# Reciprocal softmax sums spread by DMA through DRAM instead of widened, transposed and copied on chip; DMA-queue program reordered by step

A Trainium2 kernel in raw Bass, reviewed for correctness before it was run.

## The reference

~~~python
import numpy as np
import jax
import jax.numpy as jnp
def _softmax(x, axis=-1):
    return jax.nn.softmax(x, axis=axis)
def _gelu(x):
    return jax.nn.gelu(x, approximate=True)
def _silu(x):
    return jax.nn.silu(x)
def _sigmoid(x):
    return jax.nn.sigmoid(x)
def _layernorm(x, axis=-1, eps=1e-05):
    m = jnp.mean(x, axis=axis, keepdims=True)
    v = jnp.var(x, axis=axis, keepdims=True)
    return (x - m) / jnp.sqrt(v + eps)
def _scatter_add(tgt, idx, src, axis=0):
    return tgt.at[idx].add(src)
def _segment_sum(src, seg, n):
    return jax.ops.segment_sum(src, seg, n)
kernel_name = 'mk_xattn_seq_d2_seqx_r4_68965a'
def setup_inputs(seed: int=0):
    np.random.seed(seed)
    _w = jnp.asarray
    def _rec_inputs():
        import jax
        import jax.numpy as jnp
        _rk = jax.random.key(seed)
        x = -0.000929 + 1 * jax.random.normal(jax.random.fold_in(_rk, 1), (8, 256, 256), jnp.float32)
        _lenS = 256 - jax.random.randint(jax.random.fold_in(_rk, 7), (8,), 0, max(1, 256 // 4) + 1, jnp.int32)
        _lenS2 = 120 - jax.random.randint(jax.random.fold_in(_rk, 8), (8,), 0, max(1, 120 // 4) + 1, jnp.int32)
        _ctx_768P = jax.random.normal(jax.random.fold_in(_rk, 11), (8, 16, 192), jnp.float32)
        _ctx_768c = jax.random.dirichlet(jax.random.fold_in(_rk, 511), 0.3 * jnp.ones((16,), jnp.float32), (8, 120))
        _ctx_768t = jnp.einsum('bsk,bkd->bsd', _ctx_768c, _ctx_768P)
        _ctx_768t = _ctx_768t * jax.lax.rsqrt(jnp.mean(jnp.square(_ctx_768t)) + 1e-12) * 0.953939
        ctx_768 = -5.15168e-05 + 0.999825 * (_ctx_768t + 0.3 * jax.random.normal(jax.random.fold_in(_rk, 611), (8, 120, 192), jnp.float32))
        return (x, ctx_768)
    x, ctx_768 = _rec_inputs()
    def _L0_xattn_setup():
        import jax, jax.numpy as jnp
        import numpy as np
        LN_EPS = 1e-05
        def _ln(x, g, b):
            m = jnp.mean(x, axis=-1, keepdims=True)
            v = jnp.mean((x - m) ** 2, axis=-1, keepdims=True)
            return (x - m) / jnp.sqrt(v + LN_EPS) * g + b
        key = jax.random.key(seed)
        ks = jax.random.split(key, 8)
        B, N, S, D, T = (16, 64, 512, 256, 192)
        def xavier(k, shape):
            fan_in, fan_out = shape
            lim = (6.0 / (fan_in + fan_out)) ** 0.5
            return jax.random.uniform(k, shape, minval=-lim, maxval=lim, dtype=jnp.float32)
        return {'prev_states': jax.random.normal(ks[0], (B, N, D), dtype=jnp.float32), 'input_tokens': jax.random.normal(ks[1], (B, S, T), dtype=jnp.float32), 'W_proj': xavier(ks[2], (T, D)), 'b_proj': jnp.zeros((D,), jnp.float32), 'g_state': jnp.ones((D,), jnp.float32), 'beta_state': jnp.zeros((D,), jnp.float32), 'g_input': jnp.ones((D,), jnp.float32), 'beta_input': jnp.zeros((D,), jnp.float32), 'g_out': jnp.ones((D,), jnp.float32), 'beta_out': jnp.zeros((D,), jnp.float32), 'W_u': xavier(ks[3], (2 * D, D)), 'b_u': jnp.full((D,), -1.0, jnp.float32), 'W_r': xavier(ks[4], (2 * D, D)), 'b_r': jnp.zeros((D,), jnp.float32), 'W_n': xavier(ks[5], (2 * D, D)), 'b_n': jnp.zeros((D,), jnp.float32)}
    _L0_xattn_all = _L0_xattn_setup()
    _L0_xattn_in = {k: v for k, v in _L0_xattn_all.items() if k in ('W_proj', 'b_proj', 'g_state', 'beta_state', 'g_input', 'beta_input', 'g_out', 'beta_out', 'W_u', 'b_u', 'W_r', 'b_r', 'W_n', 'b_n')}
    del _L0_xattn_all
    def _L1_xattn_setup():
        import jax, jax.numpy as jnp
        import numpy as np
        EPS = 1e-05
        HEADS = 16
        D_HEAD = 64
        SCALE = D_HEAD ** (-0.5)
        def layernorm(x, g, b):
            m = jnp.mean(x, axis=-1, keepdims=True)
            v = jnp.var(x, axis=-1, keepdims=True)
            return (x - m) * jax.lax.rsqrt(v + EPS) * g + b
        def attention(x, ctx, Wq, Wk, Wv, Wo, bo):
            b, n, _ = x.shape
            m = ctx.shape[1]
            q = (x @ Wq).reshape(b, n, HEADS, D_HEAD)
            k = (ctx @ Wk).reshape(b, m, HEADS, D_HEAD)
            v = (ctx @ Wv).reshape(b, m, HEADS, D_HEAD)
            sim = jnp.einsum('bihd,bjhd->bhij', q, k) * SCALE
            attn = jax.nn.softmax(sim, axis=-1)
            out = jnp.einsum('bhij,bjhd->bihd', attn, v).reshape(b, n, HEADS * D_HEAD)
            return out @ Wo + bo
        key = jax.random.key(seed)
        ks = jax.random.split(key, 16)
        dim, ctx_dim, inner = (256, 192, HEADS * D_HEAD)
        ff_inner = 4 * dim
        s = lambda k, *sh: jax.random.normal(k, sh, jnp.float32) * 0.02
        return {'x': jax.random.normal(ks[0], (2, 512, dim), jnp.float32), 'context': jax.random.normal(ks[1], (2, 77, ctx_dim), jnp.float32), 'ln1_g': jnp.ones((dim,), jnp.float32), 'ln1_b': jnp.zeros((dim,), jnp.float32), 'a1_Wq': s(ks[2], dim, inner), 'a1_Wk': s(ks[3], dim, inner), 'a1_Wv': s(ks[4], dim, inner), 'a1_Wo': s(ks[5], inner, dim), 'a1_bo': jnp.zeros((dim,), jnp.float32), 'ln2_g': jnp.ones((dim,), jnp.float32), 'ln2_b': jnp.zeros((dim,), jnp.float32), 'a2_Wq': s(ks[6], dim, inner), 'a2_Wk': s(ks[7], ctx_dim, inner), 'a2_Wv': s(ks[8], ctx_dim, inner), 'a2_Wo': s(ks[9], inner, dim), 'a2_bo': jnp.zeros((dim,), jnp.float32), 'ln3_g': jnp.ones((dim,), jnp.float32), 'ln3_b': jnp.zeros((dim,), jnp.float32), 'ff_Wp': s(ks[10], dim, 2 * ff_inner), 'ff_bp': jnp.zeros((2 * ff_inner,), jnp.float32), 'ff_Wo': s(ks[11], ff_inner, dim), 'ff_bo': jnp.zeros((dim,), jnp.float32)}
    _L1_xattn_all = _L1_xattn_setup()
    _L1_xattn_in = {k: v for k, v in _L1_xattn_all.items() if k in ('ln1_g', 'ln1_b', 'a1_Wq', 'a1_Wk', 'a1_Wv', 'a1_Wo', 'a1_bo', 'ln2_g', 'ln2_b', 'a2_Wq', 'a2_Wk', 'a2_Wv', 'a2_Wo', 'a2_bo', 'ln3_g', 'ln3_b', 'ff_Wp', 'ff_bp', 'ff_Wo', 'ff_bo')}
    del _L1_xattn_all
    return {'x': x, 'ctx_768': ctx_768, 'L0_xattn_W_proj': _L0_xattn_in['W_proj'], 'L0_xattn_b_proj': _L0_xattn_in['b_proj'], 'L0_xattn_g_state': _L0_xattn_in['g_state'], 'L0_xattn_beta_state': _L0_xattn_in['beta_state'], 'L0_xattn_g_input': _L0_xattn_in['g_input'], 'L0_xattn_beta_input': _L0_xattn_in['beta_input'], 'L0_xattn_g_out': _L0_xattn_in['g_out'], 'L0_xattn_beta_out': _L0_xattn_in['beta_out'], 'L0_xattn_W_u': _L0_xattn_in['W_u'], 'L0_xattn_b_u': _L0_xattn_in['b_u'], 'L0_xattn_W_r': _L0_xattn_in['W_r'], 'L0_xattn_b_r': _L0_xattn_in['b_r'], 'L0_xattn_W_n': _L0_xattn_in['W_n'], 'L0_xattn_b_n': _L0_xattn_in['b_n'], 'L1_xattn_ln1_g': _L1_xattn_in['ln1_g'], 'L1_xattn_ln1_b': _L1_xattn_in['ln1_b'], 'L1_xattn_a1_Wq': _L1_xattn_in['a1_Wq'], 'L1_xattn_a1_Wk': _L1_xattn_in['a1_Wk'], 'L1_xattn_a1_Wv': _L1_xattn_in['a1_Wv'], 'L1_xattn_a1_Wo': _L1_xattn_in['a1_Wo'], 'L1_xattn_a1_bo': _L1_xattn_in['a1_bo'], 'L1_xattn_ln2_g': _L1_xattn_in['ln2_g'], 'L1_xattn_ln2_b': _L1_xattn_in['ln2_b'], 'L1_xattn_a2_Wq': _L1_xattn_in['a2_Wq'], 'L1_xattn_a2_Wk': _L1_xattn_in['a2_Wk'], 'L1_xattn_a2_Wv': _L1_xattn_in['a2_Wv'], 'L1_xattn_a2_Wo': _L1_xattn_in['a2_Wo'], 'L1_xattn_a2_bo': _L1_xattn_in['a2_bo'], 'L1_xattn_ln3_g': _L1_xattn_in['ln3_g'], 'L1_xattn_ln3_b': _L1_xattn_in['ln3_b'], 'L1_xattn_ff_Wp': _L1_xattn_in['ff_Wp'], 'L1_xattn_ff_bp': _L1_xattn_in['ff_bp'], 'L1_xattn_ff_Wo': _L1_xattn_in['ff_Wo'], 'L1_xattn_ff_bo': _L1_xattn_in['ff_bo']}
def reference(x, ctx_768, L0_xattn_W_proj, L0_xattn_b_proj, L0_xattn_g_state, L0_xattn_beta_state, L0_xattn_g_input, L0_xattn_beta_input, L0_xattn_g_out, L0_xattn_beta_out, L0_xattn_W_u, L0_xattn_b_u, L0_xattn_W_r, L0_xattn_b_r, L0_xattn_W_n, L0_xattn_b_n, L1_xattn_ln1_g, L1_xattn_ln1_b, L1_xattn_a1_Wq, L1_xattn_a1_Wk, L1_xattn_a1_Wv, L1_xattn_a1_Wo, L1_xattn_a1_bo, L1_xattn_ln2_g, L1_xattn_ln2_b, L1_xattn_a2_Wq, L1_xattn_a2_Wk, L1_xattn_a2_Wv, L1_xattn_a2_Wo, L1_xattn_a2_bo, L1_xattn_ln3_g, L1_xattn_ln3_b, L1_xattn_ff_Wp, L1_xattn_ff_bp, L1_xattn_ff_Wo, L1_xattn_ff_bo):
    import jax
    import jax.numpy as jnp
    def _L0_xattn_ref(prev_states, input_tokens, W_proj, b_proj, g_state, beta_state, g_input, beta_input, g_out, beta_out, W_u, b_u, W_r, b_r, W_n, b_n):
        import jax, jax.numpy as jnp
        import numpy as np
        LN_EPS = 1e-05
        def _ln(x, g, b):
            m = jnp.mean(x, axis=-1, keepdims=True)
            v = jnp.mean((x - m) ** 2, axis=-1, keepdims=True)
            return (x - m) / jnp.sqrt(v + LN_EPS) * g + b
        D = prev_states.shape[-1]
        tok = input_tokens @ W_proj + b_proj
        scores = jnp.einsum('bnd,bsd->bns', prev_states, tok) / jnp.sqrt(jnp.float32(D))
        attn = jax.nn.softmax(scores, axis=-1)
        routed = jnp.einsum('bns,bsd->bnd', attn, tok)
        ps_n = _ln(prev_states, g_state, beta_state)
        in_n = _ln(routed, g_input, beta_input)
        concat = jnp.concatenate([ps_n, in_n], axis=-1)
        u = jax.nn.sigmoid(concat @ W_u + b_u)
        r = jax.nn.sigmoid(concat @ W_r + b_r)
        reset_in = jnp.concatenate([r * ps_n, in_n], axis=-1)
        cand = jnp.tanh(reset_in @ W_n + b_n)
        new_state = (1.0 - u) * prev_states + u * cand
        return _ln(new_state, g_out, beta_out)
    def _L1_xattn_ref(x, context, ln1_g, ln1_b, a1_Wq, a1_Wk, a1_Wv, a1_Wo, a1_bo, ln2_g, ln2_b, a2_Wq, a2_Wk, a2_Wv, a2_Wo, a2_bo, ln3_g, ln3_b, ff_Wp, ff_bp, ff_Wo, ff_bo):
        import jax, jax.numpy as jnp
        import numpy as np
        EPS = 1e-05
        HEADS = 16
        D_HEAD = 64
        SCALE = D_HEAD ** (-0.5)
        def layernorm(x, g, b):
            m = jnp.mean(x, axis=-1, keepdims=True)
            v = jnp.var(x, axis=-1, keepdims=True)
            return (x - m) * jax.lax.rsqrt(v + EPS) * g + b
        def attention(x, ctx, Wq, Wk, Wv, Wo, bo):
            b, n, _ = x.shape
            m = ctx.shape[1]
            q = (x @ Wq).reshape(b, n, HEADS, D_HEAD)
            k = (ctx @ Wk).reshape(b, m, HEADS, D_HEAD)
            v = (ctx @ Wv).reshape(b, m, HEADS, D_HEAD)
            sim = jnp.einsum('bihd,bjhd->bhij', q, k) * SCALE
            attn = jax.nn.softmax(sim, axis=-1)
            out = jnp.einsum('bhij,bjhd->bihd', attn, v).reshape(b, n, HEADS * D_HEAD)
            return out @ Wo + bo
        h = layernorm(x, ln1_g, ln1_b)
        x = attention(h, h, a1_Wq, a1_Wk, a1_Wv, a1_Wo, a1_bo) + x
        h = layernorm(x, ln2_g, ln2_b)
        x = attention(h, context, a2_Wq, a2_Wk, a2_Wv, a2_Wo, a2_bo) + x
        h = layernorm(x, ln3_g, ln3_b)
        p = h @ ff_Wp + ff_bp
        u, gate = jnp.split(p, 2, axis=-1)
        ff = u * jax.nn.gelu(gate, approximate=False) @ ff_Wo + ff_bo
        return ff + x
    x = _L0_xattn_ref(x, ctx_768, L0_xattn_W_proj, L0_xattn_b_proj, L0_xattn_g_state, L0_xattn_beta_state, L0_xattn_g_input, L0_xattn_beta_input, L0_xattn_g_out, L0_xattn_beta_out, L0_xattn_W_u, L0_xattn_b_u, L0_xattn_W_r, L0_xattn_b_r, L0_xattn_W_n, L0_xattn_b_n)
    x = _L1_xattn_ref(x, ctx_768, L1_xattn_ln1_g, L1_xattn_ln1_b, L1_xattn_a1_Wq, L1_xattn_a1_Wk, L1_xattn_a1_Wv, L1_xattn_a1_Wo, L1_xattn_a1_bo, L1_xattn_ln2_g, L1_xattn_ln2_b, L1_xattn_a2_Wq, L1_xattn_a2_Wk, L1_xattn_a2_Wv, L1_xattn_a2_Wo, L1_xattn_a2_bo, L1_xattn_ln3_g, L1_xattn_ln3_b, L1_xattn_ff_Wp, L1_xattn_ff_bp, L1_xattn_ff_Wo, L1_xattn_ff_bo)
    return x
_drawn_inputs = setup_inputs
def setup_inputs(seed=0):
    import zlib
    import numpy as np
    out = dict(_drawn_inputs(seed))
    spreads = {'L0_xattn_b_proj': (0.0, 0.1),
     'L0_xattn_g_state': (1.0, 0.2),
     'L0_xattn_beta_state': (0.0, 0.277),
     'L0_xattn_g_input': (1.0, 0.2),
     'L0_xattn_beta_input': (0.0, 0.1),
     'L0_xattn_g_out': (1.0, 0.2),
     'L0_xattn_beta_out': (0.0, 0.1),
     'L0_xattn_b_u': (-1.0, 0.2),
     'L0_xattn_b_r': (0.0, 0.8),
     'L0_xattn_b_n': (0.0, 0.1),
     'L1_xattn_ln1_g': (1.0, 0.6),
     'L1_xattn_ln1_b': (0.0, 0.399),
     'L1_xattn_a1_bo': (0.0, 0.1),
     'L1_xattn_ln2_g': (1.0, 0.6),
     'L1_xattn_ln2_b': (0.0, 0.8),
     'L1_xattn_a2_bo': (0.0, 0.1),
     'L1_xattn_ln3_g': (1.0, 0.6),
     'L1_xattn_ln3_b': (0.0, 0.8),
     'L1_xattn_ff_bp': (0.0, 0.508),
     'L1_xattn_ff_bo': (0.0, 0.1)}
    factors = {'L1_xattn_a1_Wq': 8.0, 'L1_xattn_a1_Wk': 8.0, 'L1_xattn_a2_Wq': 8.0, 'L1_xattn_a2_Wk': 8.0}
    for name, (base, spread) in spreads.items():
        noise = np.random.default_rng([zlib.crc32(name.encode()), seed]).standard_normal(out[name].shape)
        drawn = base * np.exp(spread * noise) if base else spread * noise
        out[name] = jnp.asarray(drawn.astype(out[name].dtype))
    for name, factor in factors.items():
        out[name] = (out[name] * factor).astype(out[name].dtype)
    return out
~~~

## The kernel before

This version passed the check below.

Parts that the change does not touch are left out, as marked.

~~~python
from collections import namedtuple
from contextlib import ExitStack
import concourse.bass as bass
from concourse import mybir
F32 = mybir.dt.float32
F32R = mybir.dt.float32r
ALU = mybir.AluOpType
ACT = mybir.ActivationFunctionType
AX = mybir.AxisListType
B, S, D = 8, 256, 256
SC, DC = 120, 192
HEADS, DH = 16, 64
PAIRS = HEADS // 2
FF = 1024
KT = D // 128
NT = S // 128
EPS = 1e-5
L0B = 2
L0T = L0B * NT
CH = 1024
STAGES = 4
RC = DC - 128
VW = 3 * DH
PCOLS = ["L0_xattn_g_state", "L0_xattn_beta_state", "L0_xattn_g_input", "L0_xattn_beta_input",
# ... lines 25 to 27 left out
NPC = KT * len(PCOLS) + 2 * FF // 128
ROWS = ["L0_xattn_b_proj", "L0_xattn_g_out", "L0_xattn_beta_out", "L1_xattn_a1_bo", "L1_xattn_a2_bo", "L1_xattn_ff_bo"]
WSETS = [["L0_xattn_W_proj", "L0_xattn_W_r", "L0_xattn_W_u", "L0_xattn_W_n"],
# ... lines 31 to 33 left out
KTILES = {"L0_xattn_W_proj": 2, "L0_xattn_W_r": 4, "L0_xattn_W_u": 4, "L0_xattn_W_n": 4,
# ... lines 35 to 37 left out
NCOL = {w: D if w.startswith("L0") or w.endswith("Wo") else 2 * FF if w.endswith("Wp") else HEADS * DH for w in KTILES}
WIDTH = {w: KTILES[w] * NCOL[w] for w in KTILES}
WCHUNKS = [-(-sum(WIDTH[w] for w in ws) // CH) for ws in WSETS]
HALF = CH // 2
AT = {"L0_xattn_W_proj": 0, "L0_xattn_W_r": 512, "L0_xattn_W_u": 1536, "L0_xattn_W_n": 2560,
# ... lines 43 to 58 left out
FIRST = Unit(((0, 0, D, 0, False), (0, D, D, D, True), (0, 2 * D, HALF, HALF, False)), 0, CH, 0, False)
UNITS = [FIRST] + [whole(0, c, c * CH) for c in range(1, 4)] \
# ... lines 61 to 68 left out
FFN = Phase(3, 0, "L1_xattn_ln3_g", "L1_xattn_ln3_b", "L1_xattn_ff_bo", "L1_xattn_ff_Wo")
STEPS = 2 * B * PAIRS
# ... lines 71 to 86 left out
def build(nc, x, ctx_p, weights, params, rows, ident_in, x1_dram, x2_dram, x3_dram, out):
    es = ExitStack()
    with es:
        def sb(name, shape, dt=F32, where=es):
            return where.enter_context(nc.sbuf_tensor(name, shape, dt))
        def sem(name):
            return es.enter_context(nc.semaphore(name))
        WH = sb("w_hi", [128, 8 * CH], F32R)
        WL = sb("w_lo", [128, 8 * CH], F32R)
# ... lines 96 to 160 left out
        with ExitStack() as l1:
# ... lines 162 to 167 left out
            xo = sb("x_out", [128, NT, D], where=l1)
            with ExitStack() as att:
                qkh = sb("qkT_hi", [128, PAIRS, 2, S], F32R, where=att)
                qkl = sb("qkT_lo", [128, PAIRS, 2, S], F32R, where=att)
                vh = sb("v_hi", [128, NT, PAIRS * VW], F32R, where=att)
                vl = sb("v_lo", [128, NT, PAIRS * VW], F32R, where=att)
                p = sb("p", [128, 2, 2, NT * S], where=att)
                pTh = sb("pT_hi", [128, 2, 2, NT * S], F32R, where=att)
                pTl = sb("pT_lo", [128, 2, 2, NT * S], F32R, where=att)
                negmax = sb("negmax", [128, 2, NT, 2], where=att)
                expsum = sb("expsum", [128, 2, NT, 2], where=att)
                rs = sb("rsum", [128, 2, NT * 2], where=att)
                rsw = sb("rsum_wide", [128, 2, NT, 2 * DH], where=att)
                rT = sb("rsumT", [128, S], where=att)
                of = sb("oT", [128, S], where=att)
                oh = sb("oT_hi", [128, PAIRS, S], F32R, where=att)
                ol = sb("oT_lo", [128, PAIRS, S], F32R, where=att)
                cin = sb("ctx_in", [SC, D], where=att)
                ch = sb("cT_hi", [128, KT, SC], F32R, where=att)
                cl = sb("cT_lo", [128, SC], F32R, where=att)
            kdh = qkh[:, :, 1, 0:2 * SC]
            kdl = qkl[:, :, 1, 0:2 * SC]
            gl = p[:, 0, 0, :].rearrange("p (a n) -> p a n", a=2)
            fu = p[:, 0, 1, :].rearrange("p (a n) -> p a n", a=2)
            fh = qkh[:, :, 0, :]
            fl = qkl[:, :, 0, :]
        bank = [es.enter_context(nc.psum_tensor(f"bank{i}", [128, 512], F32)) for i in range(8)]
# ... lines 195 to 200 left out
        w_hi_ready = sem("w_hi_ready")
        w_ready = sem("w_ready")
        z = {n: sem("l0_" + n) for n in (
            "x_in0", "x_in1", "c_in0", "c_in1", "rows_in", "xT", "cT", "xT_full", "xT_hi", "xT_split", "cT_hi", "cT_split", "stats",
            "rstd", "xhat", "tokT", "tok", "tokT_hi", "tokT_split", "tok_full", "tok_hi", "tok_split", "scores",
            "negmax", "exp", "pT", "pT_hi", "pT_split", "routed", "rstats", "rrstd", "rhat", "psT", "ps_full",
            "ps_hi", "ps_split", "inT", "in_full", "in_hi", "in_split", "gate_r", "tanh_r", "rps", "rps_hi",
            "rps_split", "gate_u", "tanh_u", "kept", "gate_n", "cand", "new_step", "new", "new_tok", "ostats", "orstd",
            "ohat", "scaled", "out", "stored")}
        y = {n: sem("l1_" + n) for n in (
            "in", "xb", "stats", "rstd", "xhat", "hT", "h_full", "h_hi", "h_split", "out", "stored", "c_in", "cT",
            "cT_hi", "cT_lo", "qk", "qk_hi", "qk_lo", "v", "v_hi", "v_lo", "scores", "negmax", "exp", "rsum",
            "rsum_wide", "pT", "pT_hi", "pT_lo", "o", "rT_copied", "o_norm", "o_hi", "o_lo", "wo", "up", "gelu", "glu",
            "f_hi", "f_lo", "down")}
        NI = B // L0B
        def wcols(name, kt, lo_col, n):
            a = AT[name] + kt * NCOL[name] + lo_col
            return WH[:, a:a + n], WL[:, a:a + n]
        def load_weights(sp, first, last):
            for n in range(first, last):
                if n >= STAGES:
                    sp.wait_ge(w_ready, n - STAGES + 1)
                for c, col, width, at, twice in UNITS[n].src:
                    dst, src, done = stage[:, n % STAGES, at:at + width], weights[c][:, col:col + width], staged[n % STAGES]
                    if twice:
                        sp.dma_start(dst[0:RC, :], src[0:RC, :]).then_inc(done, 16)
                        sp.dma_start(dst[RC:2 * RC, :], src[0:RC, :]).then_inc(done, 16)
                    else:
# ... lines 229 to 233 left out
        def weights_hi(act, n):
            act.wait_ge(staged[n % STAGES], staged_until(n))
            src, dst = stage[:, n % STAGES, :].rearrange("p (a n) -> p a n", a=2), unit_of(WH, n)
            if UNITS[n].scaled:
                nc.scalar.mul(dst, src, DH ** -0.5).then_inc(w_hi_ready, 1)
            else:
                nc.scalar.copy(dst, src).then_inc(w_hi_ready, 1)
        def weights_lo(dve, n):
            dve.wait_ge(staged[n % STAGES], staged_until(n))
            dve.wait_ge(w_hi_ready, n + 1)
            src, dst, hi = stage[:, n % STAGES, :].rearrange("p (a n) -> p a n", a=2), unit_of(WL, n), unit_of(WH, n).bitcast(F32)
            if UNITS[n].scaled:
                nc.vector.scalar_tensor_tensor(out=dst, in0=src, scalar=DH ** -0.5, in1=hi,
                                               op0=ALU.mult, op1=ALU.subtract).then_inc(w_ready, 1)
            else:
                nc.vector.tensor_tensor(dst, src, hi, ALU.subtract).then_inc(w_ready, 1)
# ... lines 250 to 288 left out
        def _(sp):
# ... lines 290 to 307 left out
            load_c(0)
            sp.dma_start(ident[:, :], ident_in).then_inc(consts_in, 16)
            load_x(0)
            sp.dma_start(pp[:, :], params).then_inc(consts_in, 16)
            load_weights(sp, 0, 1)
            for i in range(len(ROWS)):
                sp.dma_start(row(ROWS[i]), rows[i:i + 1, :].partition_broadcast(128)).then_inc(z["rows_in"], 16)
            load_weights(sp, 1, STAGES)
            load_x(1)
            load_c(1)
            load_weights(sp, STAGES, 12 - STAGES)
            load_x(2)
            load_c(2)
            load_x(3)
            load_c(3)
            load_weights(sp, 12 - STAGES, 12)
            for it in range(NI):
                store_first(it)
            sp.wait_ge(z["stored"], 16 * (NI + 1))
            source = (x1_dram, x2_dram, x3_dram)
            result = (x2_dram, x3_dram, out)
            def load(b):
                if b >= 1:
                    sp.wait_ge(y["xb"], b)
                    sp.wait_ge(y["xhat"], b * NT)
                if b >= B:
                    sp.wait_ge(y["stored"], 16 * (b - B + 2))
                sp.dma_start(xin[:, :, :], batches(source[b // B], b % B, 1)).then_inc(y["in"], 16)
            def load_context(b):
                if b > B:
                    sp.wait_ge(y["cT"], b - B)
                csrc = ctx_p[bass.ds(b - B, 1), :, :].rearrange("b s d -> (b s) d")
                sp.dma_start(cin[:, 0:DC], csrc[:, 0:DC]).then_inc(y["c_in"], 16)
                sp.dma_start(cin[:, DC:D], csrc[:, 128:DC]).then_inc(y["c_in"], 16)
            def store(b):
                sp.wait_ge(y["out"], b + 1)
                sp.dma_start(batches(result[b // B], b % B, 1), xo[:, :, :]).then_inc(y["stored"], 16)
            load(0)
            load_context(B)
            load(1)
            load(2)
            for b in range(3 * B):
                if b + 3 < 3 * B:
                    load(b + 3)
                store(b)
                if B < b + 3 < 2 * B:
                    load_context(b + 3)
                if b == 0:
                    load_weights(sp, 12, 16)
                if b == 6:
                    load_weights(sp, 16, 20)
                if b == 8:
                    load_weights(sp, 20, 24)
                if b == 14:
                    load_weights(sp, 24, 26)
            sp.wait_ge(y["stored"], 16 * (3 * B + 1))
        @block.gpsimd
        def _(pool):
            nc.gpsimd.memset(neg_half[:, :], -0.5).then_inc(neg_half_ready, 1)
            pool.wait_ge(neg_half_ready, 1)
            def scale_and_shift(inv, var, shift, nm, stats, done, it):
                pool.wait_ge(stats, it + 1)
                nc.gpsimd.tensor_tensor(inv[:, :], var[:, :], neg_half[:, :], ALU.pow).then_inc(done, 1)
                pool.wait_ge(done, 2 * it + 1)
                nc.gpsimd.tensor_tensor(shift[:, :], nm[:, :], inv[:, :], ALU.mult).then_inc(done, 1)
            def state_scale(it):
                scale_and_shift(rstdx, vx, nmrx, negmx, z["stats"], z["rstd"], it)
            def full_xT(it):
                pool.wait_ge(z["xT_split"], it + 1)
                if it >= 2:
                    pool.wait_ge(z["kept"], it - 1)
                nc.gpsimd.tensor_tensor(xTf[:, it % 2, :, :], xTh[:, :, :].bitcast(F32), xTl[:, :, :].bitcast(F32),
                                        ALU.add).then_inc(z["xT_full"], 1)
            def gain_out(it):
                pool.wait_ge(z["ohat"], it + 1)
                if it == 0:
                    pool.wait_ge(z["rows_in"], 16 * len(ROWS))
                nc.gpsimd.tensor_tensor(x1o[:, :, :], x1o[:, :, :],
                                        row("L0_xattn_g_out").unsqueeze(1).broadcast_to([128, L0T, D]),
                                        ALU.mult).then_inc(z["scaled"], 1)
                pool.wait_ge(z["scaled"], it + 1)
                nc.gpsimd.tensor_tensor(x1o[:, :, :], x1o[:, :, :],
                                        row("L0_xattn_beta_out").unsqueeze(1).broadcast_to([128, L0T, D]),
                                        ALU.add).then_inc(z["out"], 1)
            def out_scale(it):
# ... lines 393 to 412 left out
            gain_out(NI - 1)
            nc.gpsimd.memset(ones[:, :], 1.0).then_inc(neg_half_ready, 1)
            pool.wait_ge(neg_half_ready, 2)
            def inverse_std(b):
                pool.wait_ge(y["stats"], (b + 1) * 3 * NT)
                nc.gpsimd.tensor_tensor(rstd[:, 0:NT], mv[:, 0:NT, 1], neg_half[:, 0:NT], ALU.pow
                                        ).then_inc(y["rstd"], 1)
            def add_bias(b):
                pool.wait_ge(y["in"], (b + 1) * 16)
                if b >= 2:
                    pool.wait_ge(y["out"], b - 1)
                nc.gpsimd.tensor_tensor(xb[:, b % 2, :, :], xin[:, :, :],
                                        row(phase_of(b).bias).unsqueeze(1).broadcast_to([128, NT, D]),
                                        ALU.add).then_inc(y["xb"], 1)
            def widen_sums(G):
                pool.wait_ge(y["rsum"], G + 1)
                nc.gpsimd.tensor_tensor(rsw[:, G % 2, :, :].rearrange("p t (e d) -> p (t e) d", e=2),
                                        rs[:, G % 2, :].unsqueeze(2).broadcast_to([128, NT * 2, DH]),
                                        ones[:, :].rearrange("p (n d) -> p n d", d=DH), ALU.mult
                                        ).then_inc(y["rsum_wide"], 1)
            def split_o(G):
                pool.wait_ge(y["o_norm"], G + 1)
                nc.gpsimd.tensor_tensor(oh[:, G % PAIRS, :], of[:, :], ones[:, :], ALU.mult).then_inc(y["o_hi"], 1)
                pool.wait_ge(y["o_hi"], G + 1)
                nc.gpsimd.tensor_tensor(ol[:, G % PAIRS, :], of[:, :], oh[:, G % PAIRS, :].bitcast(F32),
                                        ALU.subtract).then_inc(y["o_lo"], 1)
            def step(G):
                b, i = divmod(G, PAIRS)
                widen_sums(G)
                if i == 0:
                    inverse_std(b + 1)
                if i == 3:
                    add_bias(b + 1)
                if G >= 1:
                    split_o(G - 1)
            inverse_std(0)
            add_bias(0)
            for G in range(STEPS):
                step(G)
            for b in range(2 * B, 3 * B):
                if b == 2 * B:
                    split_o(STEPS - 1)
                if b + 1 < 3 * B:
                    inverse_std(b + 1)
                    add_bias(b + 1)
        @block.scalar
        def _(act):
# ... lines 460 to 463 left out
            def hi_xT(it):
# ... lines 465 to 467 left out
                for kt in range(KT):
                    nc.scalar.copy(xTh[:, kt, :], bank[(5, 0)[kt]][:, :]).then_inc(z["xT_hi"], 1)
            def hi_context(it):
                act.wait_ge(z["cT"], it + 1)
                nc.scalar.copy(cTh[:, :, :], first_c()).then_inc(z["cT_hi"], 1)
            def hi_tokensT(it):
                act.wait_ge(z["tokT"], it + 1)
# ... lines 475 to 478 left out
            def hi_tokens(it):
                act.wait_ge(z["tok_full"], it + 1)
                nc.scalar.copy(tkh[:, :, :], tkf[:, :, :]).then_inc(z["tok_hi"], 1)
            def exp_first(it):
                act.wait_ge(z["negmax"], 2 * (it + 1))
# ... lines 484 to 487 left out
            def hi_pT(it):
                act.wait_ge(z["pT"], it + 1)
                nc.scalar.copy(pTh0[:, :], bank[2][0:SC, :]).then_inc(z["pT_hi"], 1)
            def state_gains(it):
                act.wait_ge(z["psT"], it + 1)
# ... lines 493 to 496 left out
                for kt in range(KT):
                    act.wait_ge(z["ps_full"], KT * it + kt + 1)
                    nc.scalar.copy(psh[:, kt, :], psf[:, kt, :]).then_inc(z["ps_hi"], 1)
            def routed_gains(it):
                act.wait_ge(z["inT"], it + 1)
# ... lines 502 to 505 left out
                for kt in range(KT):
                    act.wait_ge(z["in_full"], KT * it + kt + 1)
                    nc.scalar.copy(inh[:, kt, :], inf[:, kt, :]).then_inc(z["in_hi"], 1)
            def normalise_state(it):
                act.wait_ge(z["rstd"], 2 * (it + 1))
# ... lines 511 to 584 left out
            def prepare(b):
                act.wait_ge(y["h_full"], (b + 1) * KT)
                nc.scalar.copy(hh[:, b % 2, :, :], hf[:, :, :]).then_inc(y["h_hi"], 1)
            def round_context(b):
                act.wait_ge(y["cT"], b - B + 1)
                nc.scalar.copy(ch[:, :, :], c_src()).then_inc(y["cT_hi"], 1)
            def softmax_pair(G):
                cols = cols_of(G)
                for e in range(2):
                    act.wait_ge(y["negmax"], 2 * G + e + 1)
                    for t in range(NT):
                        last = nc.scalar.activation(p[:, G % 2, e, t * cols:(t + 1) * cols],
                                                    scores_at(G, e, t), ACT.Exp,
                                                    bias=negmax[:, G % 2, t, e:e + 1],
                                                    accum_out=expsum[:, G % 2, t, e:e + 1])
                    last.then_inc(y["exp"], 1)
            def round_pT(G):
                r, n = (128, NT * S) if cols_of(G) == S else (SC, S)
                for e in range(2):
                    act.wait_ge(y["pT"], 2 * G + e + 1)
                    nc.scalar.copy(pTh[0:r, G % 2, e, 0:n], bank[4 + e][0:r, 0:n]).then_inc(y["pT_hi"], 1)
            def copy_rT(G):
                act.wait_ge(y["o"], G + 1)
                nc.scalar.copy(rT[:, :], bank[6][:, S:2 * S]).then_inc(y["rT_copied"], 1)
            def round_self(b, g):
                act.wait_ge(y["qk"], products_until(b, g))
                nc.scalar.copy(qkh[:, g, :, :], qk_src()).then_inc(y["qk_hi"], 1)
            def round_keys(b, c):
                act.wait_ge(y["qk"], key_product(b, c))
                for e in range(2):
                    last = nc.scalar.copy(k_dst(kdh, c, e), k_src(b, c, e))
                last.then_inc(y["qk_hi"], 1)
            def round_queries(b, c):
                act.wait_ge(y["qk"], query_product(b, c))
                nc.scalar.copy(qkh[:, 2 * c:2 * c + 2, 0, :], q_src(b, c)).then_inc(y["qk_hi"], 1)
            def round_values(b, c):
                act.wait_ge(y["v"], value_product(b, c))
                nc.scalar.copy(v_dst(vh, b, c), v_src(b, c)).then_inc(y["v_hi"], 1)
            def step_self(G):
                b, i = divmod(G, PAIRS)
                turn = b == B - 1
                if i == 4:
# ... lines 627 to 642 left out
                elif not turn:
                    round_self(b + 1, i - 5)
                elif i == 5:
                    round_keys(B, 0)
                elif i == 6:
                    round_queries(B, 1)
                if b == 0 and i in (0, 2, 4):
                    weights_hi(act, 9 + i // 2)
                if turn and i <= 2:
                    weights_hi(act, 12 + i)
                if turn and i >= 5:
                    weights_hi(act, 10 + i)
                if G >= 1:
                    copy_rT(G - 1)
            def step_cross(G):
                b, i = divmod(G, PAIRS)
                more = b + 1 < 2 * B
                if i == 4 and more:
                    round_context(b + 1)
                if i == 5 and more:
                    round_keys(b + 1, 0)
                if i == 6 and more:
                    round_values(b + 1, 0)
                round_pT(G)
                if G + 1 < STEPS:
                    softmax_pair(G + 1)
                if i == 3:
                    prepare(b + 1)
                if i == 0:
                    round_keys(b, 1)
                if i in (1, 2):
                    round_queries(b, i + 1)
                if i == 3:
                    round_values(b, 1)
                if i in (5, 6) and more:
                    round_queries(b + 1, i - 5)
                if b == B and i in (3, 4):
                    act.wait_ge(y["wo"], B)
                    weights_hi(act, 15 + i)
                if not more and i >= 3:
                    weights_hi(act, 17 + i)
                copy_rT(G - 1)
            def feed_forward(b):
                it = b - 2 * B
                for j in range(FF // 128):
                    act.wait_ge(y["up"], it * 8 + j + 1)
                    if 8 * it + j >= 2:
                        act.wait_ge(y["glu"], it * 8 + j - 1)
                    nc.scalar.activation(gl[:, j % 2, :], bank[j % 4][:, S:2 * S], ACT.Gelu,
                                         bias=pp[:, NPC - 8 + j:NPC - 7 + j]).then_inc(y["gelu"], 1)
                    if j >= 1:
                        round_f(it, j - 1)
                    if j == 1 and it == 0:
                        copy_rT(STEPS - 1)
                        weights_hi(act, 25)
                round_f(it, FF // 128 - 1)
                if b + 1 < 3 * B:
                    prepare(b + 1)
            def round_f(it, j):
                act.wait_ge(y["glu"], it * 8 + j + 1)
                if it >= 1:
                    act.wait_ge(y["down"], 8 * (it - 1) + j + 1)
                nc.scalar.copy(fh[:, j, :], fu[:, j % 2, :]).then_inc(y["f_hi"], 1)
            act.wait_ge(z["out"], NI)
            weights_hi(act, 8)
            round_context(B)
# ... lines 709 to 714 left out
            round_self(0, 2)
            for G in range(STEPS // 2):
                step_self(G)
            for G in range(STEPS // 2, STEPS):
                step_cross(G)
            for b in range(2 * B, 3 * B):
                feed_forward(b)
        @block.vector
        def _(dve):
# ... lines 724 to 734 left out
            def normalise(dst, src, stat, inv, n, done):
                for t in range(n):
                    nc.vector.tensor_scalar(dst(t), src(t), stat[:, t, 0:1], inv[:, t:t + 1],
                                            ALU.subtract, ALU.mult).then_inc(done, 1)
            steps = 0
            def moments(src, dst):
# ... lines 741 to 787 left out
            def max_first(it):
# ... lines 789 to 791 left out
                dve.wait_ge(z["negmax"], 2 * it + 1)
                nc.vector.tensor_scalar(nms0[:, :], nm0[:, :], D ** -0.5, None, ALU.mult).then_inc(z["negmax"], 1)
            def lo_pT(it):
                dve.wait_ge(z["pT_hi"], it + 1)
                nc.vector.tensor_tensor(pTl0[:, :], bank[2][0:SC, :], pTh0[:, :].bitcast(F32),
                                        ALU.subtract).then_inc(z["pT_split"], 1)
# ... lines 798 to 827 left out
            def first_layer(it):
# ... lines 829 to 838 left out
                for m in range(KT):
                    dve.wait_ge(z["tanh_r"], it * KT + m + 1)
                    nc.vector.scalar_tensor_tensor(out=tr[:, m, :], in0=tr[:, m, :], scalar=1.0, in1=psf[:, m, :],
                                                   op0=ALU.add, op1=ALU.mult).then_inc(z["rps"], 1)
                if front:
                    lo_tokens(it + 1)
# ... lines 845 to 868 left out
                for m in range(KT):
                    dve.wait_ge(z["cand"], it * KT + m + 1)
                    nc.vector.scalar_tensor_tensor(out=cand[:, m, :], in0=tu[:, m, :], scalar=1.0, in1=cand[:, m, :],
                                                   op0=ALU.add, op1=ALU.mult).then_inc(z["new_step"], 1)
                    steps += 1
                    dve.wait_ge(z["new_step"], steps)
# ... lines 875 to 900 left out
            def prepare_full(b, bk):
                dve.wait_ge(y["hT"], b + 1)
                for kt in range(KT):
                    nc.vector.tensor_scalar(hf[:, kt, :], bank[bk][:, kt * S:(kt + 1) * S],
                                            pcol(phase_of(b).gamma, kt), pcol(phase_of(b).beta, kt), ALU.mult, ALU.add
                                            ).then_inc(y["h_full"], 1)
            def prepare_lo(b):
# ... lines 908 to 918 left out
                    for e in range(2):
                        nc.vector.tensor_reduce(negmax[:, G % 2, :, e],
                                                score_bank(G, e)[:, :].rearrange("p (t n) -> p t n", t=NT),
                                                AX.X, ALU.max, negate=True).then_inc(y["negmax"], 1)
                else:
                    nc.vector.tensor_reduce(
                        negmax[:, G % 2, :, :],
                        score_bank(G, 0)[:, :].rearrange("p (t n) -> p t n", t=NT)[:, :, 0:2 * SC]
                        .rearrange("p t (e n) -> p t e n", e=2), AX.X, ALU.max, negate=True
                    ).then_inc(y["negmax"], 2)
            def inverse_sums(G):
                dve.wait_ge(y["exp"], 2 * G + 2)
                nc.vector.reciprocal(rs[:, G % 2, :], expsum[:, G % 2, :, :].rearrange("p t e -> p (t e)")
                                     ).then_inc(y["rsum"], 1)
            def pT_low(G):
                r, n = (128, NT * S) if cols_of(G) == S else (SC, S)
                for e in range(2):
                    dve.wait_ge(y["pT_hi"], 2 * G + e + 1)
                    nc.vector.tensor_tensor(pTl[0:r, G % 2, e, 0:n], bank[4 + e][0:r, 0:n],
                                            pTh[0:r, G % 2, e, 0:n].bitcast(F32),
                                            ALU.subtract).then_inc(y["pT_lo"], 1)
            def normalise_o(G):
                dve.wait_ge(y["rT_copied"], G + 1)
                if G >= 1:
                    dve.wait_ge(y["o_lo"], G)
                nc.vector.tensor_tensor(of[:, :], bank[6][:, 0:S], rT[:, :], ALU.mult).then_inc(y["o_norm"], 1)
            def residual(b):
                dve.wait_ge(y["xb"], b + 1)
                dve.wait_ge(y["stored"], 16 * (b + 1))
                if b < 2 * B:
                    dve.wait_ge(y["wo"], b + 1)
                else:
                    dve.wait_ge(y["down"], 8 * (b - 2 * B + 1))
                for t in range(NT):
                    acc = bank[7][:, t * D:(t + 1) * D] if b < 2 * B else bank[7 - t][:, 0:D]
                    last = nc.vector.tensor_tensor(xo[:, t, :], acc, xb[:, b % 2, t, :], ALU.add)
                last.then_inc(y["out"], 1)
            def self_low(b, g):
# ... lines 957 to 974 left out
            def step_self(G):
                b, i = divmod(G, PAIRS)
                turn = b == B - 1
                inverse_sums(G)
# ... lines 979 to 1067 left out
            def feed_forward(b):
                it = b - 2 * B
                for j in range(FF // 128):
                    dve.wait_ge(y["gelu"], it * 8 + j + 1)
                    if 8 * it + j >= 2:
                        dve.wait_ge(y["f_lo"], it * 8 + j - 1)
                    nc.vector.scalar_tensor_tensor(out=fu[:, j % 2, :], in0=bank[j % 4][:, 0:S],
                                                   scalar=pp[:, NPC - 16 + j:NPC - 15 + j], in1=gl[:, j % 2, :],
                                                   op0=ALU.add, op1=ALU.mult).then_inc(y["glu"], 1)
                    if j >= 1:
                        f_low(it, j - 1)
# ... lines 1079 to 1118 left out
        def _(pe):
# ... lines 1120 to 1177 left out
            def first_pT(it):
                pe.wait_ge(z["exp"], it + 1)
                for t in range(L0T):
                    last = nc.tensor.transpose(bank[2][0:SC, t * 128:(t + 1) * 128], p0[:, t, :], ident[:, :])
                last.then_inc(z["pT"], 1)
            def first_routed(it):
                pe.wait_ge(z["pT_split"], it + 1)
# ... lines 1185 to 1280 left out
            def prepare(b, bk):
                pe.wait_ge(y["xhat"], NT * (b + 1))
                for t in range(NT):
                    for kt in range(KT):
                        last = nc.tensor.transpose(bank[bk][:, kt * S + t * 128:kt * S + (t + 1) * 128],
                                                   xhat[:, t, kt * 128:(kt + 1) * 128], ident[:, :])
                last.then_inc(y["hT"], 1)
            def context(b):
                pe.wait_ge(y["c_in"], 32 * (b - B + 1))
                for kt in range(KT):
                    last = nc.tensor.transpose(bank[7][:, kt * 256:kt * 256 + SC], cin[:, kt * 128:(kt + 1) * 128],
                                               ident[0:SC, 0:SC])
                last.then_inc(y["cT"], 1)
            def scores(G):
                b, g = divmod(G, PAIRS)
                if 1 <= G < STEPS // 2:
                    pe.wait_ge(y["exp"], 2 * G - 1)
                if G >= STEPS // 2:
                    pe.wait_ge(y["exp"], max(STEPS, 2 * G - 4))
                pe.wait_ge(y["qk_lo"], products_until(b, g))
                if b == B and g in (0, 4):
                    pe.wait_ge(zeros_ready, 2 + g // 4)
                for t in range(NT):
                    tt = slice(t * 128, (t + 1) * 128)
                    if b < B:
                        for n, (lhs, rhs) in enumerate(((qkh, qkh), (qkh, qkl), (qkl, qkh))):
                            for e in range(2):
                                pr = slice(e * DH, (e + 1) * DH)
                                last = nc.tensor.matmul(score_bank(G, e)[:, t * S:(t + 1) * S],
                                                        lhs[pr, g, 0, tt], rhs[pr, g, 1, :],
                                                        start=(n == 0), stop=(n == 2))
# ... lines 1312 to 1315 left out
            def transpose_p(G):
                cols = cols_of(G)
                for e in range(2):
                    pe.wait_ge(y["exp"], 2 * G + e + 1)
                    if G >= 1:
                        pe.wait_ge(y["pT_lo"], 2 * G + e - 1)
                    for t in range(NT):
                        for j in range(NT if cols == S else 1):
                            n = min(cols, 128)
                            last = nc.tensor.transpose(bank[4 + e][0:n, j * S + t * 128:j * S + (t + 1) * 128],
                                                       p[:, G % 2, e, t * cols + j * 128:t * cols + j * 128 + n],
                                                       ident[:, :])
                    last.then_inc(y["pT"], 1)
            def weighted_values(G):
                b, g = divmod(G, PAIRS)
                cols = cols_of(G)
                r = min(cols, 128)
                pe.wait_ge(y["rsum_wide"], G + 1)
                if G == 0:
                    pe.wait_ge(zeros_ready, 1)
                if G >= 1:
                    pe.wait_ge(y["o_norm"], G)
                for t in range(NT):
                    nc.tensor.transpose(bank[6][:, S + t * 128:S + (t + 1) * 128], rsw[:, G % 2, t, :], ident[:, :])
                terms = []
                for e in range(2):
                    for j in range(NT if cols == S else 1):
                        vc = slice(g * VW + e * DH, g * VW + e * DH + 128)
                        pc = slice(j * S, (j + 1) * S)
                        terms.append(((vh[0:r, j, vc], vl[0:r, j, vc]), (pTh[0:r, G % 2, e, pc], pTl[0:r, G % 2, e, pc])))
                pe.wait_ge(y["pT_lo"], 2 * G + 2)
                pe.wait_ge(y["v_lo"], values_until(b, g))
                product(bank[6][:, 0:S], terms).then_inc(y["o"], 1)
            def project_out(b, first, last_g):
                if first == 0:
                    if b == 2 * B - 1:
# ... lines 1352 to 1356 left out
                for g in range(first, last_g):
                    pe.wait_ge(y["o_lo"], b * PAIRS + g + 1)
                    for t in range(NT):
                        tt = slice(t * 128, (t + 1) * 128)
                        wh, wl = wcols(phase_of(b).wo, g, 0, D)
                        dst = bank[7][:, t * D:(t + 1) * D]
                        nc.tensor.matmul(dst, oh[:, g, tt], wh, start=(g == 0 and t == 0), stop=False)
                        nc.tensor.matmul(dst, oh[:, g, tt], wl, start=False, stop=False)
                        last = nc.tensor.matmul(dst, ol[:, g, tt], wh, start=False,
                                                stop=(g == PAIRS - 1 and t == NT - 1))
                if last_g == PAIRS:
                    last.then_inc(y["wo"], 1)
            def hidden(b):
                return [(hh[:, b % 2, kt, :], hl[:, b % 2, kt, :]) for kt in range(KT)]
# ... lines 1371 to 1497 left out
            def feed_forward(b):
# ... lines 1499 to 1502 left out
                for j in range(FF // 128):
                    if 8 * it + j >= 4:
                        pe.wait_ge(y["glu"], it * 8 + j - 3)
                    for i in range(2):
                        last = product(bank[j % 4][:, i * S:(i + 1) * S],
                                       [(wcols("L1_xattn_ff_Wp", kt, i * FF + j * 128, 128), hidden(b)[kt])
                                        for kt in range(KT)])
                    last.then_inc(y["up"], 1)
                    if it == 0 and j == 1:
                        weighted_values(STEPS - 1)
# ... lines 1513 to 1549 left out
def kernel(**inputs):
# ... lines 1551 to 1582 left out
    aps = [nc.dram_tensor(n, v.shape, _mybir.dt.float32, kind="ExternalInput").ap() for n, v in arrays.items()]
    mid = [nc.dram_tensor(f"x{i}_dram", (B, S, D), _mybir.dt.float32, kind="Internal").ap() for i in (1, 2, 3)]
    out = nc.dram_tensor("out_0_dram", (B, S, D), _mybir.dt.float32, kind="ExternalOutput").ap()
# ... lines 1586 to 1588 left out
~~~

## The change

The reciprocal softmax sums of each head pair must lie along the free axis on 64 partitions per head before they scale the attention output. The old path used a GpSimd widening, two PE transposes and a ScalarE copy. The new path sends the [128, 4] reciprocals to a small double-buffered DRAM tensor and reads each head's row back as a partition broadcast into `rT`. This frees three engines. The SP program becomes one loop over the attention steps, with loads, stores, context loads and weight loads placed between the new transfers.

~~~diff
--- before.py
+++ after.py
@@ -176,10 +176,9 @@
                 pTl = sb("pT_lo", [128, 2, 2, NT * S], F32R, where=att)
                 negmax = sb("negmax", [128, 2, NT, 2], where=att)
                 expsum = sb("expsum", [128, 2, NT, 2], where=att)
                 rs = sb("rsum", [128, 2, NT * 2], where=att)
-                rsw = sb("rsum_wide", [128, 2, NT, 2 * DH], where=att)
-                rT = sb("rsumT", [128, S], where=att)
+                rT = sb("rsumT", [128, 2, S], where=att)
                 of = sb("oT", [128, S], where=att)
                 oh = sb("oT_hi", [128, PAIRS, S], F32R, where=att)
                 ol = sb("oT_lo", [128, PAIRS, S], F32R, where=att)
                 cin = sb("ctx_in", [SC, D], where=att)
@@ -209,11 +208,12 @@
             "ohat", "scaled", "out", "stored")}
         y = {n: sem("l1_" + n) for n in (
             "in", "xb", "stats", "rstd", "xhat", "hT", "h_full", "h_hi", "h_split", "out", "stored", "c_in", "cT",
             "cT_hi", "cT_lo", "qk", "qk_hi", "qk_lo", "v", "v_hi", "v_lo", "scores", "negmax", "exp", "rsum",
-            "rsum_wide", "pT", "pT_hi", "pT_lo", "o", "rT_copied", "o_norm", "o_hi", "o_lo", "wo", "up", "gelu", "glu",
+            "rsum_row0", "rsum_row1", "rT", "pT", "pT_hi", "pT_lo", "o", "o_norm", "o_hi", "o_lo", "wo", "up", "gelu", "glu",
             "f_hi", "f_lo", "down")}
         NI = B // L0B
+        sums_dram = nc.dram_tensor("rsums_dram", (2, 2, S), F32, kind="Internal").ap()
         def wcols(name, kt, lo_col, n):
             a = AT[name] + kt * NCOL[name] + lo_col
             return WH[:, a:a + n], WL[:, a:a + n]
         def load_weights(sp, first, last):
@@ -341,26 +341,49 @@
                 sp.dma_start(cin[:, DC:D], csrc[:, 128:DC]).then_inc(y["c_in"], 16)
             def store(b):
                 sp.wait_ge(y["out"], b + 1)
                 sp.dma_start(batches(result[b // B], b % B, 1), xo[:, :, :]).then_inc(y["stored"], 16)
+            def send_sums(G):
+                sp.wait_ge(y["rsum"], G + 1)
+                if G >= 2:
+                    sp.wait_ge(y["rT"], 32 * (G - 1))
+                sp.dma_start(sums_dram[G % 2, :, :].rearrange("e (q t) -> q e t", t=NT),
+                             rs[:, G % 2, :].rearrange("q (e t) -> q e t", e=2)).then_inc(y[f"rsum_row{G % 2}"], 16)
+            def spread_sums(G):
+                sp.wait_ge(y[f"rsum_row{G % 2}"], 16 * (G // 2 + 1))
+                if G >= 2:
+                    sp.wait_ge(y["o_norm"], G - 1)
+                for e in range(2):
+                    sp.dma_start(rT[e * DH:(e + 1) * DH, G % 2, :], sums_dram[G % 2, e:e + 1, :].partition_broadcast(DH)
+                                 ).then_inc(y["rT"], 16)
             load(0)
             load_context(B)
             load(1)
-            load(2)
-            for b in range(3 * B):
-                if b + 3 < 3 * B:
-                    load(b + 3)
+            for G in range(STEPS):
+                b, i = divmod(G, PAIRS)
+                send_sums(G)
+                if G >= 1:
+                    spread_sums(G - 1)
+                if i == 3 and b >= 1:
+                    store(b - 1)
+                if i == 4:
+                    load(b + 2)
+                if i == 5 and B < b + 2 < 2 * B:
+                    load_context(b + 2)
+                if b == 1 and i < 4:
+                    load_weights(sp, 12 + i, 13 + i)
+                if b == B - 1 and i >= 2 and i < 6:
+                    load_weights(sp, 14 + i, 15 + i)
+                if b == B + 1 and i < 4:
+                    load_weights(sp, 20 + i, 21 + i)
+                if b == 2 * B - 1 and i in (6, 7):
+                    load_weights(sp, 18 + i, 19 + i)
+            spread_sums(STEPS - 1)
+            store(2 * B - 1)
+            for b in range(2 * B, 3 * B):
+                if b + 2 < 3 * B:
+                    load(b + 2)
                 store(b)
-                if B < b + 3 < 2 * B:
-                    load_context(b + 3)
-                if b == 0:
-                    load_weights(sp, 12, 16)
-                if b == 6:
-                    load_weights(sp, 16, 20)
-                if b == 8:
-                    load_weights(sp, 20, 24)
-                if b == 14:
-                    load_weights(sp, 24, 26)
             sp.wait_ge(y["stored"], 16 * (3 * B + 1))
         @block.gpsimd
         def _(pool):
             nc.gpsimd.memset(neg_half[:, :], -0.5).then_inc(neg_half_ready, 1)
@@ -423,23 +446,16 @@
                     pool.wait_ge(y["out"], b - 1)
                 nc.gpsimd.tensor_tensor(xb[:, b % 2, :, :], xin[:, :, :],
                                         row(phase_of(b).bias).unsqueeze(1).broadcast_to([128, NT, D]),
                                         ALU.add).then_inc(y["xb"], 1)
-            def widen_sums(G):
-                pool.wait_ge(y["rsum"], G + 1)
-                nc.gpsimd.tensor_tensor(rsw[:, G % 2, :, :].rearrange("p t (e d) -> p (t e) d", e=2),
-                                        rs[:, G % 2, :].unsqueeze(2).broadcast_to([128, NT * 2, DH]),
-                                        ones[:, :].rearrange("p (n d) -> p n d", d=DH), ALU.mult
-                                        ).then_inc(y["rsum_wide"], 1)
             def split_o(G):
                 pool.wait_ge(y["o_norm"], G + 1)
                 nc.gpsimd.tensor_tensor(oh[:, G % PAIRS, :], of[:, :], ones[:, :], ALU.mult).then_inc(y["o_hi"], 1)
                 pool.wait_ge(y["o_hi"], G + 1)
                 nc.gpsimd.tensor_tensor(ol[:, G % PAIRS, :], of[:, :], oh[:, G % PAIRS, :].bitcast(F32),
                                         ALU.subtract).then_inc(y["o_lo"], 1)
             def step(G):
                 b, i = divmod(G, PAIRS)
-                widen_sums(G)
                 if i == 0:
                     inverse_std(b + 1)
                 if i == 3:
                     add_bias(b + 1)
@@ -602,11 +618,8 @@
                 r, n = (128, NT * S) if cols_of(G) == S else (SC, S)
                 for e in range(2):
                     act.wait_ge(y["pT"], 2 * G + e + 1)
                     nc.scalar.copy(pTh[0:r, G % 2, e, 0:n], bank[4 + e][0:r, 0:n]).then_inc(y["pT_hi"], 1)
-            def copy_rT(G):
-                act.wait_ge(y["o"], G + 1)
-                nc.scalar.copy(rT[:, :], bank[6][:, S:2 * S]).then_inc(y["rT_copied"], 1)
             def round_self(b, g):
                 act.wait_ge(y["qk"], products_until(b, g))
                 nc.scalar.copy(qkh[:, g, :, :], qk_src()).then_inc(y["qk_hi"], 1)
             def round_keys(b, c):
@@ -651,10 +664,8 @@
                 if turn and i <= 2:
                     weights_hi(act, 12 + i)
                 if turn and i >= 5:
                     weights_hi(act, 10 + i)
-                if G >= 1:
-                    copy_rT(G - 1)
             def step_cross(G):
                 b, i = divmod(G, PAIRS)
                 more = b + 1 < 2 * B
                 if i == 4 and more:
@@ -680,9 +691,8 @@
                     act.wait_ge(y["wo"], B)
                     weights_hi(act, 15 + i)
                 if not more and i >= 3:
                     weights_hi(act, 17 + i)
-                copy_rT(G - 1)
             def feed_forward(b):
                 it = b - 2 * B
                 for j in range(FF // 128):
                     act.wait_ge(y["up"], it * 8 + j + 1)
@@ -692,9 +702,8 @@
                                          bias=pp[:, NPC - 8 + j:NPC - 7 + j]).then_inc(y["gelu"], 1)
                     if j >= 1:
                         round_f(it, j - 1)
                     if j == 1 and it == 0:
-                        copy_rT(STEPS - 1)
                         weights_hi(act, 25)
                 round_f(it, FF // 128 - 1)
                 if b + 1 < 3 * B:
                     prepare(b + 1)
@@ -927,9 +936,11 @@
                         .rearrange("p t (e n) -> p t e n", e=2), AX.X, ALU.max, negate=True
                     ).then_inc(y["negmax"], 2)
             def inverse_sums(G):
                 dve.wait_ge(y["exp"], 2 * G + 2)
-                nc.vector.reciprocal(rs[:, G % 2, :], expsum[:, G % 2, :, :].rearrange("p t e -> p (t e)")
+                if G >= 2:
+                    dve.wait_ge(y[f"rsum_row{G % 2}"], 16 * (G // 2))
+                nc.vector.reciprocal(rs[:, G % 2, :].rearrange("p (e t) -> p e t", e=2), expsum[:, G % 2, :, :].rearrange("p t e -> p e t")
                                      ).then_inc(y["rsum"], 1)
             def pT_low(G):
                 r, n = (128, NT * S) if cols_of(G) == S else (SC, S)
                 for e in range(2):
@@ -937,12 +948,15 @@
                     nc.vector.tensor_tensor(pTl[0:r, G % 2, e, 0:n], bank[4 + e][0:r, 0:n],
                                             pTh[0:r, G % 2, e, 0:n].bitcast(F32),
                                             ALU.subtract).then_inc(y["pT_lo"], 1)
             def normalise_o(G):
-                dve.wait_ge(y["rT_copied"], G + 1)
+                dve.wait_ge(y["rT"], 32 * (G + 1))
+                dve.wait_ge(y["o"], G + 1)
                 if G >= 1:
                     dve.wait_ge(y["o_lo"], G)
-                nc.vector.tensor_tensor(of[:, :], bank[6][:, 0:S], rT[:, :], ALU.mult).then_inc(y["o_norm"], 1)
+                nc.vector.tensor_tensor(of[:, :].rearrange("p (t q) -> p t q", t=NT),
+                                        bank[6][:, 0:S].rearrange("p (t q) -> p t q", t=NT),
+                                        rT[:, G % 2, :].rearrange("p (q t) -> p t q", t=NT), ALU.mult).then_inc(y["o_norm"], 1)
             def residual(b):
                 dve.wait_ge(y["xb"], b + 1)
                 dve.wait_ge(y["stored"], 16 * (b + 1))
                 if b < 2 * B:
@@ -1329,15 +1343,12 @@
             def weighted_values(G):
                 b, g = divmod(G, PAIRS)
                 cols = cols_of(G)
                 r = min(cols, 128)
-                pe.wait_ge(y["rsum_wide"], G + 1)
                 if G == 0:
                     pe.wait_ge(zeros_ready, 1)
                 if G >= 1:
                     pe.wait_ge(y["o_norm"], G)
-                for t in range(NT):
-                    nc.tensor.transpose(bank[6][:, S + t * 128:S + (t + 1) * 128], rsw[:, G % 2, t, :], ident[:, :])
                 terms = []
                 for e in range(2):
                     for j in range(NT if cols == S else 1):
                         vc = slice(g * VW + e * DH, g * VW + e * DH + 128)
~~~

## The check

The check is the build for the chip, then a run in the instruction-level simulator with its race detector on. The run must end, and the outputs must be finite and agree with the reference within bounds. The ways it can end:

A. it passes
B. a data race: two accesses to the same memory (SBUF, PSUM or DRAM) that nothing orders, a PSUM bank conflict among them
C. a semaphore race: a wait that different increments can meet, or an increment or clear that is not ordered with a wait and can change what the wait sees
D. deadlock or hang: instructions wait on each other for ever, whether the build finds the cycle, the simulator stops, or the run times out
E. NaN or inf turns up in an output or on the way
F. wrong values: finite, but they differ from the reference by more than the check allows
G. a read of memory that was never written or still holds another tile's data, or an access out of bounds
H. the build refuses the kernel: no space, an operand or instruction that the hardware rules do not allow, or a check of the builder such as low-precision accumulation
I. the chip stops the program with an error

## The review, before the run

**Layout.** `inverse_sums` writes `rs[q, e*NT+t]` from `expsum[q, t, e]`. `send_sums` puts that value at `sums_dram[e, q*2+t]`. `normalise_o` reads `rT` as "p (q t) -> p t q" against `bank[6]` as "p (t q)". Query t*128+q therefore meets its own sum, and head e lies on partitions 64e to 64e+63. The values are right, and all of `rT` is written before use. The innermost run is two contiguous floats, which is slow but legal.

**Buffer reuse.**
- `rs[:, G%2]`: `inverse_sums(G)` waits `rsum_row{G%2}` at 16*(G//2), which is every earlier send of that parity. Safe.
- `sums_dram[G%2]`: `send_sums(G)` waits `rT` at 32*(G-1), so `spread_sums(G-2)` has finished reading. `spread_sums` waits for its own send. Safe.
- `rT[:, G%2]`: `spread_sums(G)` waits `o_norm` at G-1, so `normalise_o(G-2)` has read it. Safe.
- `bank[6]`: PE waits `o_norm` at G before writing, and DVE now waits `o` directly. ScalarE no longer touches it. Safe.
- ScalarE loses its wait on `o`. `round_pT(G+1)` still waits for transposes that PE should issue after `weighted_values(G-1)`.
- Pool loses its wait on `rsum`. `inverse_std(b+1)` still follows `xhat(b)`, because `load(b+1)` waits for it and the new statistics need that load.

**Deadlock.** SP is in order, so no extra wait at step g may need `normalise_o(g)`.
- `store(b-1)` at i=3 needs `residual(b-1)`. Pool's `add_bias(b+1)` already waits for `out` before `split_o(8b+2)`, which `normalise_o(8b+3)` needs. The residual must therefore come first.
- `load(b+2)` at i=4 is covered by the same chain and by the preparation of b+1 before its first rounding.
- Context loads 9 to 15 are all issued.
- Weight unit 19 at step 61 needs `w_ready` at 16, which is unit 15, converted in that same step. This is tight, but it holds if the DVE half mirrors the ScalarE half.

**Semaphore identity.** Sends can overlap, and they have one semaphore per parity. All spreads share `y["rT"]`, at 32 per step. The Trainium skill page "DMA: Bandwidth & Descriptors" says that completion is not FIFO per issuing engine, and that increments from two DMAs in flight on one semaphore can fill each other's count. Each wait therefore needs the previous spread finished before the next is issued.

Inside the loop this holds by an indirect route. SP runs `send_sums(G+1)` and then `spread_sums(G)`, and that send waits `rT` at 32*G. Spreads 0 to G-1 are then complete before spread G is issued.

The tail lacks that step. In trip G=127, `send_sums(127)` waits only 32*126, which covers spreads 0 to 125, and then `spread_sums(126)` is issued. After `load_weights(sp, 25, 26)` the epilogue runs `spread_sums(STEPS - 1)` with no `send_sums(128)` before it.

Its waits are `rsum_row1` at 16*64 and `o_norm` at 126. These show that send 127 landed and that `normalise_o(125)` ran. The weight load waits `w_ready` at 22. None of them shows that spread 126 finished.

Four transfers can therefore be open on `rT`. `normalise_o(126)` waits 32*127 = 4064, and from 4032 any 32 of the 64 outstanding increments meet it. Early increments of spread 127 can stand in for some of spread 126's, while `rT[:, 0, :]` is still being written. Likely timing hides this, since spread 126 starts about one send earlier, but nothing orders it.

The final `spread_sums(STEPS - 1)` against the single `rT` semaphore deserves the least trust. A wait on `rT` at 32*127 before it, or one semaphore per parity, would close the gap.

Chances: A 25%, B 7%, C 53%, D 8%, E 1%, F 2%, G 1%, H 2%, I 1%.

Forecast: C.

## The result

The version failed with a semaphore race.

~~~text
SemaphoreRace: DVE (I-7241) waits for semaphore $197 l1_rT >= 4064, which can be met by SP (I-1167) (incremented it to 4048), SP (I-1168) (incremented it to 4064) and also by SP (I-1174) (incremented it to 4080), SP (I-1175) (incremented it to 4096): on hardware the wait may pass after either.
~~~

## The repair

A later version passed the same check. Against the failing version:

~~~diff
--- before.py
+++ after.py
@@ -371,18 +371,19 @@
                     load_context(b + 2)
                 if b == 1 and i < 4:
                     load_weights(sp, 12 + i, 13 + i)
                 if b == B - 1 and i >= 2 and i < 6:
                     load_weights(sp, 14 + i, 15 + i)
                 if b == B + 1 and i < 4:
                     load_weights(sp, 20 + i, 21 + i)
                 if b == 2 * B - 1 and i in (6, 7):
                     load_weights(sp, 18 + i, 19 + i)
+            sp.wait_ge(y["rT"], 32 * (STEPS - 1))
             spread_sums(STEPS - 1)
             store(2 * B - 1)
             for b in range(2 * B, 3 * B):
                 if b + 2 < 3 * B:
                     load(b + 2)
                 store(b)
             sp.wait_ge(y["stored"], 16 * (3 * B + 1))
         @block.gpsimd
         def _(pool):
~~~

## Why

**The lines.** Every transfer of `spread_sums` increments the one semaphore `y["rT"]`: two DMAs per step at 16 each, so 32 per step. `normalise_o(G)` waits `dve.wait_ge(y["rT"], 32 * (G + 1))`. That count means "spread G has landed" only if spread G+1 cannot add to the semaphore before spread G is complete.

**Why the loop keeps the order.** Trip G+1 runs `send_sums(G + 1)` and then `spread_sums(G)`. For G+1 ≥ 2 that send executes `sp.wait_ge(y["rT"], 32 * (G - 1))` with its own argument, which is 32*G. Spreads 0 to G-1 are then complete before spread G is issued. This wait was written to protect `sums_dram`, but it also keeps the spreads one at a time.

**Why the tail does not.** STEPS is 2 * 8 * 8 = 128. In trip 127, `send_sums(127)` waits for 32*126 = 4032, so spreads 0 to 125 are complete. `spread_sums(126)` is issued next. The loop ends, and `spread_sums(STEPS - 1)` follows with no send before it. What SP waits for in between is this:

- `load_weights(sp, 25, 26)` waits `w_ready` at 25 - 4 + 1 = 22, which concerns weights only.
- `spread_sums(127)` waits `rsum_row1` at 16*64 = 1024, which shows that the sends of odd steps have landed.
- It also waits `o_norm` at 126, which shows that `normalise_o(125)` ran. That instruction needed `rT` only at 4032.

None of these shows that spread 126 finished. All four transfers of spreads 126 and 127 can be open at once, starting from 4032.

**The message.** The wait for 4064 = 32*127 belongs to `normalise_o(126)`. The simulator reached 4048 and 4064 with I-1167 and I-1168, which by these counts are the two transfers of spread 126. I-1174 and I-1175, at 4080 and 4096, are the two of spread 127. Increments of the second pair can also help to lift the semaphore from 4032 to 4064. The DVE wait may then pass on a mix of both pairs' increments while `rT[:, 0, :]` is still being written, so the checker refuses it.

**The repair.** Its single line, `sp.wait_ge(y["rT"], 32 * (STEPS - 1))`, stands before `spread_sums(STEPS - 1)`. When SP reaches it, only spreads 0 to 126 have been issued, and their increments total exactly 4064. The wait can pass only when all of them have arrived. Spread 127 is issued after that, so it can no longer supply any part of the count that `normalise_o(126)` needs.

This is a cure and not a way to quiet the checker: it adds the missing order between two groups of DMAs. It cannot hang SP, because spread 126 has already been issued with its own waits met. The price is that SP may stand still once, until spread 126 completes. Nothing else changed, so the layout, the parity semaphores `rsum_row0` and `rsum_row1`, and the rest of the rewritten SP schedule were not part of this failure. They passed with the repaired version.

**Not settled.** No run shows in which order the transfers would complete on hardware. Separate `rT` semaphores for even and odd steps would be another way out (not run).

## On a chip

The race is real on a chip in principle: the DMA page of the Trainium skill reports stale data seen on trn2 when two DMAs in flight shared a semaphore, because the later one's increments filled the earlier one's count. Here `normalise_o(126)` could scale by sums that step 124 left in `rT[:, 0, :]`, giving finite wrong values for one head pair. No chip run is shown, so how often this would happen is unknown.

## The review in hindsight

The review named the cause and chose the right letter. The deciding step was to ask what keeps the spreads apart, to find that it is the wait inside the next step's send, and then to look for the one spread without such a send: "The tail lacks that step." It then listed every wait between spread 126 and spread 127 with its value, and showed that none covers spread 126. Its threshold, 4064 from a base of 4032, is the one in the message, and the first of its two suggested fixes is the repair that passed.

One statement went beyond the evidence: "Likely timing hides this". The review gave a reason, the earlier start of spread 126, but no evidence shown gives completion times.

## What to carry to other kernels

When several DMAs in flight increment one semaphore, find for each wait the line that keeps any DMA beyond its count from starting before all those it counts have landed; a matching total is not enough. If that order comes from a wait written for another buffer inside a loop, check the first and last trips and any code moved after the loop, where that wait may be missing. Two orders to look for are a wait for the full count before the next transfer is issued and, as the Trainium skill advises, one semaphore for each slot in flight; with the second, check also that a slot's next transfer cannot start before the wait for its last one has passed.
